# A change to a kernel

A Trainium2 kernel in Tile. Each change is traced through the code before it is run; then its result is given, and at the end why.

## The inputs

From the reference program:

~~~python
kernel_name = 'mk_conv_seq_d4_conv_nchw64_578b1a'
~~~

The reference program's inputs, by name, type and shape:

~~~text
x: float32 [4, 64, 64, 64]
L0_conv_dwh_w: float32 [64, 1, 3, 1]
L0_conv_dwh_b: float32 [64]
L0_conv_dww_w: float32 [64, 1, 1, 3]
L0_conv_dww_b: float32 [64]
L0_conv_conv_w: float32 [64, 64, 1, 1]
L0_conv_conv_b: float32 [64]
L0_conv_bn_g: float32 [64]
L0_conv_bn_b: float32 [64]
L0_conv_bn_m: float32 [64]
L0_conv_bn_v: float32 [64]
L0_conv_ln_g: float32 [64]
L0_conv_ln_b: float32 [64]
L0_conv_in_proj_w: float32 [256, 64]
L0_conv_convd_w: float32 [128, 1, 4]
L0_conv_convd_b: float32 [128]
L0_conv_x_proj_w: float32 [36, 128]
L0_conv_dt_proj_w: float32 [128, 4]
L0_conv_dt_proj_b: float32 [128]
L0_conv_A_log: float32 [128, 16]
L0_conv_Dp: float32 [128]
L0_conv_out_proj_w: float32 [64, 128]
L1_conv_hd_w: float32 [96, 64]
L1_conv_hm_in_w: float32 [384, 96]
L1_conv_hm_conv_w: float32 [192, 1, 4]
L1_conv_hm_conv_b: float32 [192]
L1_conv_hm_xproj_w: float32 [198, 192]
L1_conv_hm_dproj_w: float32 [192, 6]
L1_conv_hm_dproj_b: float32 [192]
L1_conv_hm_A_log: float32 [192, 96]
L1_conv_hm_D: float32 [192]
L1_conv_hm_out_w: float32 [96, 192]
L1_conv_hu_w: float32 [64, 96]
L1_conv_hn_gamma: float32 [64]
L1_conv_hn_beta: float32 [64]
L1_conv_hn_mean: float32 [64]
L1_conv_hn_var: float32 [64]
L1_conv_wd_w: float32 [96, 64]
L1_conv_wm_in_w: float32 [384, 96]
L1_conv_wm_conv_w: float32 [192, 1, 4]
L1_conv_wm_conv_b: float32 [192]
L1_conv_wm_xproj_w: float32 [198, 192]
L1_conv_wm_dproj_w: float32 [192, 6]
L1_conv_wm_dproj_b: float32 [192]
L1_conv_wm_A_log: float32 [192, 96]
L1_conv_wm_D: float32 [192]
L1_conv_wm_out_w: float32 [96, 192]
L1_conv_wu_w: float32 [64, 96]
L1_conv_wn_gamma: float32 [64]
L1_conv_wn_beta: float32 [64]
L1_conv_wn_mean: float32 [64]
L1_conv_wn_var: float32 [64]
L2_conv_w1: float32 [32, 64, 3, 3]
L2_conv_b1: float32 [32]
L2_conv_w2: float32 [9, 32, 1, 1]
L2_conv_b2: float32 [9]
L3_conv_in_proj_w: float32 [256, 64]
L3_conv_conv_w: float32 [128, 4]
L3_conv_conv_b: float32 [128]
L3_conv_x_proj_w: float32 [36, 128]
L3_conv_dt_proj_w: float32 [128, 4]
L3_conv_dt_proj_b: float32 [128]
L3_conv_A_log: float32 [128, 16]
L3_conv_D: float32 [128]
L3_conv_out_proj_w: float32 [64, 128]
L3_conv_proj_w: float32 [64, 64]
L3_conv_proj_b: float32 [64]
L3_conv_ln_g: float32 [64]
L3_conv_ln_b: float32 [64]
~~~

## The kernel

This version passes the check below. Parts that the changes do not touch are left out, as marked.

~~~python
import math
from collections import deque
from contextlib import ExitStack
import concourse.bass as bass
import concourse.tile as tile
from concourse import mybir
from concourse._compat import with_exitstack
from concourse.masks import make_identity
F32 = mybir.dt.float32
AF = mybir.ActivationFunctionType
ALU = mybir.AluOpType
AX = mybir.AxisListType
PSUM = bass.MemoryType.PSUM
# ... lines 14 to 16 left out
NB, C, H, W = 4, 64, 64, 64
HW = H * W
TOK = 512
NCH = HW // TOK
ROWS = TOK // W
DIN = 128
NST = 16
D1, N1 = 192, 96
DH = D1 // 2
QT = 256
QS = QT // 64
NQ = HW // QT
NTL = QT // 128
NT1 = HW // 128
NH = N1 // 2
GC = 48
UN = 8
NBK = N1 // UN
UC = 2 * D1
SPARE = 512 - UC
SHIFT = 18.0
LN_EPS = math.log(1e-6)
ATANH = (
    1.999999670871089,
    0.666760028445399,
# ... lines 42 to 56 stand in the diff
        nc = self.nc
        self.const = ctx.enter_context(tc.tile_pool(name="const", bufs=1))
        self.xp = ctx.enter_context(tc.tile_pool(name="xp", bufs=1))
        with tc.tile_pool(name="setup", bufs=1) as sp, tc.tile_pool(
# ... lines 61 to 68 stand in the diff
        )
    def ctile(self, shape, name):
        return self.const.tile(shape, F32, name=name, tag=name)
    def load(self, pool, name, shape):
        t = pool.tile(shape, F32, name=f"t_{name}", tag=f"t_{name}")
        self.nc.sync.dma_start(t, self.a[name])
        return t
    def rsqrt_eps(self, out, in_, eps, t):
        nc = self.nc
        nc.scalar.activation(out, in_, AF.Ln, bias=eps * 2.0**-46, scale=2.0**-46)
        nc.scalar.activation(out, out, AF.Exp, bias=self.unscale[0 : out.shape[0]], scale=-0.5)
# ... lines 80 to 108 stand in the diff
        for i in reversed(traced):
            if i.name == last.get("seen"):
                break
            new.append(i)
        for i in reversed(new):
            if i.engine in ENGINES:
                if i.engine in last:
                    self.tc.add_manual_dep(
                        i, last[i.engine].name,
                        mybir.DependencyInfo(
                            mybir.DependencyClass.NoSync, mybir.DependencyReason.DATA
                        ),
                        reason="in_order",
                    )
                last[i.engine] = i
        last["seen"] = traced[-1].name
    def mm(self, out, lhsT, rhs, start=True, stop=True):
        self.nc.tensor.matmul(out, lhsT=lhsT, rhs=rhs, start=start, stop=stop)
    def setup(self, sp, pp):
        nc = self.nc
        self.use_exp()
        self.unscale = self.ctile([128, 1], "unscale")
        nc.vector.memset(self.unscale, -23.0 * math.log(2.0))
        self.shift = self.ctile([128, 1], "shift")
        nc.vector.memset(self.shift, -SHIFT)
        self.ln_half = self.ctile([128, 1], "ln_half")
        nc.vector.memset(self.ln_half, -math.log(2.0))
        self.ln_eps = self.ctile([128, 1], "ln_eps")
        nc.vector.memset(self.ln_eps, LN_EPS)
        self.ident = ident = self.ctile([128, 128], "ident")
        make_identity(nc, ident)
        self.tri_in = ti = self.ctile([128, 128], "tri_in")
# ... lines 141 to 146 left out
        self.tri_after = ta = self.ctile([128, 128], "tri_after")
# ... lines 148 to 153 left out
        self.tri2 = t2 = self.ctile([128, 64], "tri2")
        nc.vector.tensor_tensor(t2, ti[:, 0:64], ti[:, 64:128], ALU.add)
# ... lines 156 to 159 left out
        nc.vector.tensor_tensor(
            m48, ident[0 : 64 + GC, 0:GC], ident[0 : 64 + GC, 64 : 64 + GC], ALU.add
        )
        self.mean64 = self.ctile([C, C], "mean64")
        nc.vector.memset(self.mean64, 1.0 / C)
        self.cen64 = self.ctile([C, C], "cen64")
        nc.vector.tensor_tensor(self.cen64, ident[0:C, 0:C], self.mean64, ALU.subtract)
        self.setup_l0(sp, pp)
        self.l1 = [self.setup_l1(sp, pp, d) for d in "wh"]
        self.l1_beta = self.ctile([C, 1], "l1_beta")
        nc.vector.tensor_tensor(self.l1_beta, self.l1[0]["beta"], self.l1[1]["beta"], ALU.add)
        self.l2_w1 = self.ctile([2 * C, 9, 32], "l2_w1")
        self.l2_b1 = self.ctile([C, 1], "l2_b1")
        self.l2_w2 = self.ctile([C, 2, 9], "l2_w2")
        nc.vector.memset(self.l2_w2, 0.0)
        self.l2_b2 = self.ctile([128, 9], "l2_b2")
        nc.sync.dma_start(self.l2_b2, self.a["l2_b2"].to_broadcast([128, 9]))
# ... lines 177 to 180 left out
        self.setup_l3(sp, pp)
    def bn_scale(self, out_s, out_b, g, b, m, v):
        nc = self.nc
        self.rsqrt_eps(out_s, v, 1e-5, out_b)
        nc.vector.scalar_tensor_tensor(out_s, out_s, -0.5, g, ALU.mult, ALU.mult)
        nc.vector.tensor_tensor(out_b, m, out_s, ALU.mult)
        nc.vector.tensor_tensor(out_b, b, out_b, ALU.subtract)
    def setup_mamba(self, sp, pp, n):
        nc = self.nc
        m = {}
        m["vec"] = vec = self.load(self.const, f"{n}_v128", [DIN, 7 + NST])
        m["A"] = A = self.ctile([DIN, NST], f"{n}_A")
        nc.scalar.activation(A, vec[:, 7:], AF.Exp)
        nc.vector.tensor_scalar(A, A, -1.0, None, ALU.mult)
        inx = self.load(sp, f"{n}_inx", [DIN, C])
        m["wk"] = wk = self.ctile([C, 4, DIN], f"{n}_wk")
        for k in range(4):
            wt = sp.tile([DIN, C], F32, name=f"{n}_wt{k}", tag="wt")
            nc.vector.tensor_scalar(wt, inx, vec[:, k : k + 1], None, ALU.mult)
            ps = pp.tile([128, 512], F32, name=f"{n}_pwk{k}", tag="ps")
            nc.tensor.transpose(ps[0:C, 0:DIN], wt, self.ident)
            nc.vector.tensor_copy(wk[:, k, :], ps[0:C, 0:DIN])
        m["wz"] = self.load(self.const, f"{n}_inz", [C, DIN])
        xdt = self.load(sp, f"{n}_xdt", [4, DIN])
        dtw = self.load(sp, f"{n}_dtw", [4, DIN])
        ps = pp.tile([128, 512], F32, name=f"{n}_pwdt", tag="ps")
# ... lines 207 to 213 stand in the diff
        nc = self.nc
        v = self.load(self.const, "l0_v64", [C, 15])
        col = lambda i: v[:, i : i + 1]
        cw = self.load(sp, "l0_conv", [C, C])
        taps = self.ctile([C, 5], "l0_taps")
        nc.vector.tensor_tensor(taps[:, 0:1], col(10), col(13), ALU.add)
        nc.vector.tensor_scalar(taps[:, 0:1], taps[:, 0:1], 1.0, None, ALU.add)
        for i, s in ((1, 9), (2, 11), (3, 12), (4, 14)):
            nc.vector.tensor_copy(taps[:, i : i + 1], col(s))
        self.l0_wt = self.ctile([C, 5, C], "l0_wt")
        for i in range(5):
            nc.vector.tensor_scalar(self.l0_wt[:, i, :], cw, taps[:, i : i + 1], None, ALU.mult)
        self.l0_s = self.ctile([C, 1], "l0_s")
        self.l0_b = self.ctile([C, 1], "l0_b")
        t = self.ctile([C, 2], "l0_t")
        nc.vector.tensor_tensor(t[:, 0:1], col(0), col(1), ALU.add)
        ps = pp.tile([128, 512], F32, name="l0_pb", tag="ps")
        self.mm(ps[0:C, 0:1], cw, t[:, 0:1])
        nc.vector.tensor_tensor(t[:, 1:2], ps[0:C, 0:1], col(2), ALU.add)
        nc.vector.tensor_tensor(t[:, 1:2], col(5), t[:, 1:2], ALU.subtract)
        self.bn_scale(self.l0_s, self.l0_b, col(3), col(4), t[:, 1:2], col(6))
        self.l0_g, self.l0_beta = self.ctile([C, 1], "l0_g"), col(8)
        nc.vector.tensor_scalar(self.l0_g, col(7), -0.5, None, ALU.mult)
        self.m0 = self.setup_mamba(sp, pp, "l0")
        self.l0_out = self.load(self.const, "l0_out", [DIN, C])
    def setup_l3(self, sp, pp):
        nc = self.nc
        v = self.load(self.const, "l3_v64", [C, 3])
        self.l3_g, self.l3_beta = self.ctile([C, 1], "l3_g"), v[:, 2:3]
        nc.vector.tensor_scalar(self.l3_g, v[:, 1:2], -0.5, None, ALU.mult)
        self.m3 = self.setup_mamba(sp, pp, "l3")
        nc.vector.memset(self.m3["state"], 0.0)
        ow = self.load(sp, "l3_out", [C, DIN])
        pw = self.load(sp, "l3_proj", [C, C])
        ps = pp.tile([128, 512], F32, name="l3_pp", tag="ps")
        self.mm(ps[:, 0:C], ow, pw)
        self.l3_p = self.ctile([DIN, C], "l3_p")
        nc.vector.tensor_copy(self.l3_p, ps[:, 0:C])
        mu = sp.tile([DIN, 1], F32, name="l3_mu")
        nc.vector.tensor_reduce(mu, self.l3_p, AX.X, ALU.add)
        nc.vector.tensor_scalar(mu, mu, 1.0 / C, None, ALU.mult)
        nc.vector.tensor_scalar(self.l3_p, self.l3_p, mu, None, ALU.subtract)
        ps = pp.tile([128, 512], F32, name="l3_pb", tag="ps")
        self.mm(ps[0:C, 0:1], self.cen64, v[:, 0:1])
        self.l3_pb = self.ctile([C, 1], "l3_pbc")
        nc.vector.tensor_copy(self.l3_pb, ps[0:C, 0:1])
        self.tail = self.ctile([C, 3], "tail")
        nc.vector.memset(self.tail, 0.0)
    def setup_l1(self, sp, pp, d):
# ... lines 263 to 266 left out
        ps = pp.tile([128, 512], F32, name=f"{n}_pin", tag="ps")
        P = slice(0, C) if d == "w" else slice(C, 2 * C)
        self.mm(ps[P, 0 : 2 * D1], hd, inw)
        w["wres"] = self.ctile([2 * C, D1], f"{n}_wres")[P]
        nc.vector.tensor_copy(w["wres"], ps[P, D1 : 2 * D1])
        cw = sp.tile([2 * C, 4, D1], F32, name=f"{n}_cw", tag="cw")[P]
        nc.sync.dma_start(cw, self.a[f"{n}_cw"].unsqueeze(0).to_broadcast([C, 4, D1]))
        w["wk"] = self.ctile([2 * C, 4, D1], f"{n}_wk")[P]
        for k in range(4):
            nc.vector.tensor_tensor(w["wk"][:, k, :], ps[P, 0:D1], cw[:, k, :], ALU.mult)
        w["cb"] = self.load(self.const, f"{n}_cb", [DH, 2])
        w["D"] = self.load(self.const, f"{n}_D", [DH, 2])
        xdt = self.load(sp, f"{n}_xdt", [6, D1])
        dtw = self.load(sp, f"{n}_dtw", [6, D1])
        w["wx"] = wx = self.ctile([DH, 2, D1], f"{n}_wx")
        for h in range(2):
            ps = pp.tile([128, 512], F32, name=f"{n}_pdt{h}", tag="ps")
            self.mm(ps[0:DH, 0:D1], xdt[:, h * DH : (h + 1) * DH], dtw)
            nc.vector.tensor_copy(wx[:, h, :], ps[0:DH, 0:D1])
        w["xbc"] = xbc = self.ctile([DH, 2, 2, N1 + 1], f"{n}_xbc")
        got = self.load(sp, f"{n}_xbc", [DH, 2, 2, N1])
        nc.vector.tensor_copy(xbc[:, :, :, 0:N1], got)
        nc.vector.tensor_copy(xbc[:, :, :, N1:], got[:, :, :, 0:1])
        w["dtb"] = self.ctile([128, D1], f"{n}_dtb")
        nc.sync.dma_start(w["dtb"], self.a[f"{n}_dtb"].to_broadcast([128, D1]))
        w["A"] = A = self.ctile([64 + GC, 2, N1], f"{n}_A")
        nc.vector.memset(A, 0.0)
        nc.sync.dma_start(A[0:GC], self.a[f"{n}_A"][0:GC])
        nc.sync.dma_start(A[64:], self.a[f"{n}_A"][GC:])
        nc.vector.tensor_scalar(A, A, -5.0, 5.0, ALU.max, ALU.min)
        nc.scalar.activation(A, A, AF.Exp)
        nc.vector.tensor_scalar(A, A, -1.0, -5.0, ALU.mult, ALU.max)
        bn = self.load(sp, f"{n}_bn", [C, 4])
        s = sp.tile([C, 1], F32, name=f"{n}_s", tag="s")
        w["beta"] = self.ctile([C, 1], f"{n}_beta")
        self.bn_scale(s, w["beta"], bn[:, 0:1], bn[:, 1:2], bn[:, 2:3], bn[:, 3:4])
        hu = self.load(sp, f"{n}_hu", [C, N1])
        nc.vector.tensor_scalar(hu, hu, s, None, ALU.mult)
        ps = pp.tile([128, 512], F32, name=f"{n}_phu", tag="ps")
        nc.tensor.transpose(ps[0:N1, 0:C], hu, self.ident[0:C, 0:C])
        huT = sp.tile([N1, C], F32, name=f"{n}_huT", tag="huT")
        nc.vector.tensor_copy(huT, ps[0:N1, 0:C])
        ow = self.load(sp, f"{n}_out", [N1, D1])
        w["wo"] = self.ctile([DH, 2, C], f"{n}_wo")
        for h in range(2):
            ps = pp.tile([128, 512], F32, name=f"{n}_pwo{h}", tag="ps")
# ... lines 313 to 486 stand in the diff
        nc.gpsimd.memset(x2[0:C], 0.0)
        with ExitStack() as ctx:
            p = {
                "A": ctx.enter_context(tc.tile_pool(name=f"b{b}_A", bufs=1)),
                "q": ctx.enter_context(tc.tile_pool(name=f"b{b}_q", bufs=2)),
                "u": ctx.enter_context(tc.tile_pool(name=f"b{b}_u", bufs=3)),
                "z": ctx.enter_context(tc.tile_pool(name=f"b{b}_z", bufs=2, space=PSUM)),
                "S": ctx.enter_context(tc.tile_pool(name=f"b{b}_S", bufs=1, space=PSUM)),
                "y": ctx.enter_context(tc.tile_pool(name=f"b{b}_y", bufs=1, space=PSUM)),
            }
            for d in range(2):
                self.scan1(b, d, p, x1, x2)
        return x2
    def scan1(self, b, d, p, x1, x2):
        nc, w = self.nc, self.l1[d]
        A3 = p["A"].tile([64 + GC, 2, N1 + 1, GC], F32, name=f"A3_{b}{d}", tag="A3")
        for x in range(2):
            for lo, hi in ((0, N1), (N1, N1 + 1)):
                shape = [64 + GC, hi - lo, GC]
                nc.vector.tensor_tensor(
                    A3[:, x, lo:hi],
                    w["A"][:, x, lo % N1 : lo % N1 + hi - lo].unsqueeze(2).to_broadcast(shape),
                    self.mask48.unsqueeze(1).to_broadcast(shape),
                    ALU.mult,
                )
        def tokens(q, k):
            i = q * QS
            return x1[d * C : (d + 1) * C, 3 + i : 3 + i + QS, k : k + W]
        def pre(q, cx):
            n = f"b{b}{d}_{q}"
            T = lambda shape, tag, **k: p["q"].tile(shape, F32, name=f"{n}_{tag}", tag=tag, **k)
            v = T([DH, 4, QT], "v", bufs=1)
            cx["us"] = us = T([DH, 4, QT], "us")
# ... lines 520 to 529 stand in the diff
            steps = []
            step = lambda me, *fs: steps.append((*(me or (None, None)), fs))
            STT = nc.vector.scalar_tensor_tensor
            half = lambda x: x.rearrange("p (b t) -> p b t", b=2)
            def conv(h):
                def mm(ps):
                    for i in range(2):
                        for k in range(4):
                            self.mm(
                                ps[0:DH, i, :], w["wk"][:, k, h * DH : (h + 1) * DH],
                                tokens(q, k)[:, 2 * i : 2 * i + 2], k == 0, k == 3,
                            )
                def ev(ps):
                    nc.vector.tensor_scalar(
                        half(v[:, h]), ps[0:DH], w["cb"][:, h : h + 1], None, ALU.add
                    )
                return mm, ev
            def res(h):
                def mm(ps):
                    for i in range(2):
                        self.mm(
                            ps[0:DH, i, :], w["wres"][:, h * DH : (h + 1) * DH],
                            tokens(q, 3)[:, 2 * i : 2 * i + 2],
                        )
                return mm, lambda ps: nc.vector.tensor_copy(half(v[:, 2 + h]), ps[0:DH])
            def dt(i):
                def mm(ps):
                    for j in range(2):
                        for h in range(2):
                            self.mm(
                                ps[:, j, 0:DH], us[:, h, i * 128 : (i + 1) * 128],
                                w["wx"][:, h, j * DH : (j + 1) * DH], h == 0, h == 1,
                            )
                def ev(ps):
                    nc.vector.tensor_tensor(
                        half(dv[:, i]), ps[:, :, 0:DH], half(w["dtb"]), ALU.add
                    )
                return mm, ev
            def bc(i, x):
                def mm(ps):
                    for s in range(2):
                        t0 = i * 128 + s * 64
                        for h in range(2):
                            self.mm(
                                ps[64 * s : 64 * s + 64, x, 0:N1], us[:, h, t0 : t0 + 64],
                                w["xbc"][:, h, x, s : s + N1].rearrange("p (i t) -> p t i", t=2),
                                h == 0, h == 1,
                            )
# ... lines 578 to 587 left out
                def mm(ps):
                    for h in range(2):
                        nc.tensor.transpose(
                            ps[:, h, 0:DH], us[:, h, i * 128 : (i + 1) * 128], self.ident[0:DH, 0:DH]
                        )
# ... lines 593 to 597 left out
            def after(i):
                def mm(ps):
                    for x in range(2):
                        for j in range(2):
                            c = (2 * x + j) * GC
                            self.mm(
                                ps[64 * j : 64 * j + 64, x, :], dl[:, i, c : c + 64], self.tri_after
                            )
                return mm, lambda ps: nc.vector.tensor_copy(cx["T"][i], ps[0 : 64 + GC])
            def gate(x):
                hs = slice(2 * x, 2 * x + 2)
                return (
                    lambda: nc.scalar.activation(us[:, hs], v[:, hs], AF.Sigmoid),
                    lambda: nc.vector.tensor_tensor(us[:, hs], v[:, hs], us[:, hs], ALU.mult),
                )
            def first():
                nc.gpsimd.memset(dl[:, :, D1:], 0.0)
                nc.scalar.activation(u, dv, AF.Abs)
                nc.scalar.activation(u, u, AF.Sigmoid, bias=self.ln_half, scale=-1.0)
                nc.scalar.activation(s2, u, AF.Square)
                nc.scalar.activation(po, u, AF.Square, scale=ATANH[3] ** 0.5)
# ... lines 619 to 642 left out
        def post(q, i, cx, yt):
# ... lines 644 to 650 left out
            def skip(ps):
                sl = slice(i * 128, (i + 1) * 128)
# ... lines 653 to 675 left out
            if i == NTL - 1:
                gate = lambda: nc.vector.tensor_tensor(yg, yg, us[:, 2:4], ALU.mult)
                steps += [(None, None, (gate,)), (out, into, ())]
            return steps
        def bank(k):
            return p["S"].tile([128, 2, 512], F32, name=f"b{b}{d}_u{k}_S", tag="S")
        def now(steps):
# ... lines 683 to 692 left out
        blocks, zs, S, ys = {}, {}, {}, {}
# ... lines 694 to 701 left out
        def expand(k):
# ... lines 703 to 705 left out
            P = slice(kb * UN // 2, (kb + 1) * UN // 2)
# ... lines 707 to 715 left out
            for s in range(2):
                for j in range(2):
                    rows, n0 = slice(64 * j, 64 * j + GC), kb * UN + s
# ... lines 719 to 751 left out
        def scan(k):
            t, bk, kb, u = where(k)
            e, _, tB, _ = blocks[bk]
            ps = S[k] = bank(k)
            for j in range(2):
                i = 2 * u + j
                for s, t in ((0, 0), (1, 0), (0, 1), (1, 1)):
                    rows, h = slice(64 * s, 64 * s + 64), t ^ s
                    self.mm(
                        ps[64 * h : 64 * h + 64, t, j * D1 : (j + 1) * D1], tB[rows, t, i, :],
                        e[rows, t, i, :],
                    )
# ... lines 764 to 767 left out
        def collect(k):
# ... lines 769 to 771 left out
            _, r, _, dC = blocks[bk]
            first, last = kb == 0 and u == 0, kb == NBK - 1 and u == 1
            if first:
                ys[t] = p["y"].tile([128, 2, 512], F32, name=f"{n}_y", tag="y")
            for j in range(2 * u, 2 * u + 2):
                for h, x in ((0, 0), (1, 0), (0, 1), (1, 1)):
                    rows, s = slice(64 * h, 64 * h + 64), x ^ h
# ... lines 779 to 803 left out
        last = {"seen": nc.cur_bb.bb.instructions[-1].name}
        for k in range(nu):
            q, at = divmod(k, per)
# ... lines 807 to 832 left out
        now([st for _, st in ways])
    def layer2(self, b, x2):
        nc, tc = self.nc, self.tc
        x3 = self.xp.tile([C, HW + 3], F32, name=f"x3_{b}", tag="xb")
        nc.gpsimd.tensor_copy(x3[:, 0:3], self.tail)
        nc.scalar.copy(x2[C:, 0 : H // 2 + 2, :], x2[0:C, H // 2 :, :])
        with ExitStack() as ctx:
            sp = ctx.enter_context(tc.tile_pool(name=f"c{b}_s", bufs=2))
            ps = ctx.enter_context(tc.tile_pool(name=f"c{b}_ps", bufs=4, space=PSUM))
            pb = ctx.enter_context(tc.tile_pool(name=f"c{b}_pb", bufs=4, space=PSUM))
            rows = lambda x: x.rearrange("p (r w) -> p r w", w=W)
            pick = sp.tile([18, 9, 2 * C], F32, name=f"pick{b}", tag="pick", bufs=1)
# ... lines 845 to 852 left out
            def weights(c):
                n = f"c{b}_{c}"
                p1 = ps.tile([128, TOK], F32, name=f"{n}_p1", tag="ps")
                for k in range(9):
                    for h in range(2):
                        P = slice(h * C, (h + 1) * C)
# ... lines 859 to 865 left out
                p2 = ps.tile([128, TOK], F32, name=f"{n}_p2", tag="ps")
# ... lines 867 to 872 left out
                st = sp.tile([128, 8], F32, name=f"{n}_st", tag="st")
                wide = st.unsqueeze(2).to_broadcast([128, 8, 9])
# ... lines 875 to 887 left out
                p3 = ps.tile([128, TOK], F32, name=f"{n}_p3", tag="ps")
# ... lines 889 to 896 left out
            def filtered(c, wT):
# ... lines 898 to 901 left out
                    pk = pb.tile([128, TOK], F32, name=f"{n}_pk{k}", tag="pb")
# ... lines 903 to 907 left out
                for h in range(2):
                    P = slice(h * C, (h + 1) * C)
                    t0 = 3 + c * TOK + h * HW // 2
# ... lines 911 to 986 left out
~~~

## The check

Each version is built for the chip and then run in the instruction-level simulator with its race detector on. The run must end, and the outputs must be finite and agree with the reference within bounds. A version can fail by a data race, a semaphore race, a deadlock, NaN or inf, wrong values, a read of memory that it has not written, or a refusal by the build. The simulator fills memory that was never written with NaN and refuses most reads of bytes that still belong to an earlier tile. Tile gives a tile its slot at its first write; tiles of one tag take their slots in the order in which the code first writes them, while other ready work may be reordered; a deadlock over slots is found when the kernel is built. The race detector takes semaphore waits and drains, with what follows from them, as order. Queue order serves between TensorE's matmuls and transposes, except in the row-tile case below; on another engine it does not order a compute instruction's write after an earlier compute instruction's read, whatever the distance. It also counts as data races, when nothing orders them, two engines on one PSUM bank and 32-partition quadrant, reads included; two matmuls from different row tiles of one tiling mode into one bank and quadrant; and two Pool instructions in which different Q7 cores both read or both write the same 16 partitions, the cores being counted from each operand's start partition. A wait on an engine's compute instruction covers its earlier compute instructions. Most reads of SBUF or PSUM bytes last written under another tensor's name are refused, padding included.

## Change 1, to the kernel above

~~~diff
--- before.py
+++ after.py
@@ -42,15 +42,6 @@
     0.3958946159878695,
     0.3422605061875253,
 )
-LOG1P = (
-    0.9999987483024597,
-    -0.4998696446418762,
-    0.3310944736003876,
-    -0.23503851890563965,
-    0.1492237150669098,
-    -0.0664016604423523,
-    0.014140978455543518,
-)
 class Net:
     def __init__(self, ctx, tc, a):
         self.tc, self.nc, self.a = tc, tc.nc, a
@@ -61,8 +52,12 @@
             name="setup_ps", bufs=2, space=PSUM
         ) as pp:
             self.setup(sp, pp)
+        self.use_exp()
+        self.mambas("a", 0, None, None)
         for b in range(NB):
-            self.image(b)
+            x2 = self.layer1(b, self.x1)
+            self.use_exp()
+            self.mambas(f"d{b}", b + 1, b, self.layer2(b, x2))
     def use_exp(self):
         self.tc.keep_in_program_order(
             self.nc.scalar.preload_act_table_set("natural_log_exp_and_others")
@@ -80,29 +75,6 @@
         nc.scalar.activation(t, out, AF.Square)
         nc.vector.scalar_tensor_tensor(t, in_, eps, t, ALU.add, ALU.mult)
         nc.vector.scalar_tensor_tensor(out, t, 3.0, out, ALU.subtract, ALU.mult)
-    def silu(self, out, v, t):
-        nc = self.nc
-        nc.scalar.activation(t, v, AF.Abs)
-        nc.scalar.activation(t, t, AF.Exp, scale=-1.0)
-        nc.scalar.activation(t, t, AF.Ln, bias=1.0)
-        nc.vector.scalar_tensor_tensor(t, v, 0.0, t, ALU.min, ALU.subtract)
-        nc.scalar.activation(t, t, AF.Exp)
-        nc.vector.tensor_tensor(out, v, t, ALU.mult)
-    def softplus_steps(self, out, v, u, p):
-        nc = self.nc
-        def first():
-            nc.scalar.activation(u, v, AF.Abs)
-            nc.scalar.activation(u, u, AF.Exp, scale=-1.0)
-        def second():
-            nc.vector.tensor_scalar(p, u, LOG1P[6], LOG1P[5], ALU.mult, ALU.add)
-            nc.vector.tensor_tensor(p, p, u, ALU.mult)
-            for c in LOG1P[4:1:-1]:
-                nc.vector.scalar_tensor_tensor(p, p, c, u, ALU.add, ALU.mult)
-        def third():
-            for c in LOG1P[1::-1]:
-                nc.vector.scalar_tensor_tensor(p, p, c, u, ALU.add, ALU.mult)
-            nc.vector.scalar_tensor_tensor(out, v, 0.0, p, ALU.max, ALU.add)
-        return [first, second, third]
     def in_order(self, last):
         traced = self.nc.cur_bb.bb.instructions
         new = []
@@ -207,7 +179,15 @@
         self.mm(ps[:, 0:DIN], xdt, dtw)
         m["wdt"] = self.ctile([DIN, DIN], f"{n}_wdt")
         nc.vector.tensor_copy(m["wdt"], ps[:, 0:DIN])
-        m["xbc"] = self.load(self.const, f"{n}_xbc", [DIN, 2 * NST])
+        xbc = self.load(sp, f"{n}_xbc", [DIN, 2 * NST])
+        m["x4"] = x4 = self.ctile([DIN, 4, 32], f"{n}_x4")
+        nc.vector.memset(x4, 0.0)
+        nc.vector.tensor_copy(
+            x4[:, :, 0 : NST // 2].rearrange("p (x t) j -> p x t j", t=2),
+            xbc.rearrange("p (x j t) -> p x t j", x=2, t=2),
+        )
+        m["D"] = self.ctile([DIN, DIN], f"{n}_D")
+        nc.vector.tensor_scalar(m["D"], self.ident, vec[:, 6:7], None, ALU.mult)
         m["state"] = self.ctile([DIN, NST], f"{n}_state")
         return m
     def setup_l0(self, sp, pp):
@@ -313,174 +293,296 @@
             self.mm(ps[0:DH, 0:C], ow[:, h * DH : (h + 1) * DH], huT)
             nc.vector.tensor_copy(w["wo"][:, h, :], ps[0:DH, 0:C])
         return w
-    def image(self, b):
-        self.use_exp()
-        x1 = self.layer0(b)
-        x2 = self.layer1(b, x1)
-        self.use_exp()
-        x3 = self.layer2(b, x2)
-        self.layer3(b, x3)
-    def mamba_pools(self, ctx, n):
-        tc = self.tc
-        p = {}
-        p["w"] = ctx.enter_context(tc.tile_pool(name=f"{n}_w", bufs=1))
-        p["s"] = ctx.enter_context(tc.tile_pool(name=f"{n}_s", bufs=2))
-        p["n"] = ctx.enter_context(tc.tile_pool(name=f"{n}_n", bufs=3))
-        p["bc"] = ctx.enter_context(tc.tile_pool(name=f"{n}_bc", bufs=4, space=PSUM))
-        p["ps"] = ctx.enter_context(tc.tile_pool(name=f"{n}_ps", bufs=4, space=PSUM))
-        return p
-    def mamba_bcast(self, p, m, n):
-        t = p["w"].tile([DIN, 2 * NST, DIN], F32, name=f"{n}_xb", tag="xb")
-        self.nc.vector.tensor_copy(t, m["xbc"].unsqueeze(2).to_broadcast([DIN, 2 * NST, DIN]))
-        return t
-    def mamba_front(self, p, m, src, n):
+    def mambas(self, n, b0, b3, x3):
+        nc, tc = self.nc, self.tc
+        with ExitStack() as ctx:
+            p = {}
+            for k, bufs in (("w", 1), ("s", 2), ("n", 2)):
+                p[k] = ctx.enter_context(tc.tile_pool(name=f"{n}_{k}", bufs=bufs))
+            p["ps"] = ctx.enter_context(tc.tile_pool(name=f"{n}_ps", bufs=1, space=PSUM))
+            jobs = self.layer3(b3, x3, p) if b3 is not None else []
+            if b0 < NB:
+                jobs += self.layer0(b0, p)
+            for _, f in jobs[0]["front"]:
+                f()
+            last = {"seen": nc.cur_bb.bb.instructions[-1].name}
+            sums = before = None
+            self.spread(p, jobs[0], 0, 0)
+            for job, after in zip(jobs, jobs[1:] + [None]):
+                places = [[] for _ in range(17)]
+                for at, f in after["front"] if after else ():
+                    places[at].append(f)
+                for at, f in before["post"] if before else ():
+                    late = before["m"] is self.m3 and after is not None and after["m"] is self.m0
+                    places[at + 5 if late and at > 1 else at].append(f)
+                sums = self.scan(p, job, after, places, sums, last)
+                before = job
+            sums()
+            for _, f in before["post"]:
+                f()
+            if b3 is not None and b0 == NB:
+                return
+            self.x1 = jobs[-1]["x1"]()
+    def spread(self, p, job, x, i):
+        ps = p["ps"].tile([DIN, 2, TOK], F32, name=f"{job['n']}_bc{x}{i}", tag=f"bc{x}")
+        for t in range(2):
+            r = 64 * x + 32 * t
+            pick = self.ident[r : r + 8, r + i : r + i + 1].to_broadcast([8, DIN])
+            self.mm(ps[:, t, :], pick, job["bc"][r : r + 8])
+        job["ps", x] = ps
+    def scan(self, p, job, after, places, sums, last):
+        nc, m, n = self.nc, job["m"], job["n"]
+        xc, dl, wx = job["xc"], job["dl"], job["wx"]
+        wide = wx.unsqueeze(1).to_broadcast([DIN, 2, TOK])
+        def decay(i):
+            a = p["n"].tile([DIN, 2, TOK], F32, name=f"{n}_a{i}", tag="a")
+            for t in range(2):
+                j = 2 * i + t
+                nc.scalar.activation(a[:, t, :], dl, AF.Exp, scale=m["A"][:, j : j + 1])
+            return a
+        a = decay(0)
+        for i in range(NST // 2):
+            T = lambda tag: p["n"].tile([DIN, 2, TOK], F32, name=f"{n}_{tag}{i}", tag=tag)
+            self.spread(p, job, 1, i)
+            if i == 1:
+                job["y"] = p["ps"].tile([DIN, TOK], F32, name=f"{n}_y", tag="y")
+                self.mm(job["y"], m["D"], xc, True, False)
+            if sums:
+                sums()
+            g, h, o = T("g"), T("h"), T("o")
+            nc.vector.tensor_tensor(g, job["ps", 0], wide, ALU.mult)
+            now, a = a, decay(i + 1) if i + 1 < NST // 2 else None
+            for f in places[2 * i]:
+                f()
+            for t in range(2):
+                st = m["state"][:, 2 * i + t : 2 * i + t + 1]
+                nc.vector.tensor_tensor_scan(
+                    h[:, t, :], now[:, t, :], g[:, t, :], st, ALU.mult, ALU.add
+                )
+            nc.gpsimd.tensor_copy(m["state"][:, 2 * i : 2 * i + 2], h[:, :, TOK - 1])
+            if i + 1 < NST // 2:
+                self.spread(p, job, 0, i + 1)
+            elif after:
+                self.spread(p, after, 0, 0)
+            for f in places[2 * i + 1]:
+                f()
+            nc.vector.tensor_tensor(o, job["ps", 1], h, ALU.mult)
+            def sums(i=i, o=o):
+                for t in range(2):
+                    self.mm(
+                        job["y"], self.ident, o[:, t, :], False, i == NST // 2 - 1 and t == 1
+                    )
+            if i == NST // 2 - 1:
+                for f in places[16]:
+                    f()
+            self.in_order(last)
+        return sums
+    def mamba_front(self, p, job, src, at):
+        nc, m, n = self.nc, job["m"], job["n"]
+        vec, t = m["vec"], {}
+        S = lambda tag, *k: p["s"].tile([DIN, *k, TOK], F32, name=f"{n}_{tag}", tag=tag)
+        P = lambda tag: p["ps"].tile([DIN, TOK], F32, name=f"{n}_{tag}", tag="ps")
+        act, STT = nc.scalar.activation, nc.vector.scalar_tensor_tensor
+        def conv():
+            t["pc"] = P("pc")
+            for k in range(4):
+                self.mm(t["pc"], m["wk"][:, k, :], src(k), k == 0, k == 3)
+        def conv_out():
+            t["v"] = S("v", 2)
+            act(t["v"][:, 0, :], t["pc"], AF.Identity, bias=vec[:, 4:5])
+        def gate():
+            t["pz"] = P("pz")
+            self.mm(t["pz"], m["wz"], src(3))
+            nc.scalar.copy(t["v"][:, 1, :], t["pz"])
+        def silu1():
+            t["t"] = S("t", 2)
+            act(t["t"], t["v"], AF.Abs)
+            act(t["t"], t["t"], AF.Exp, scale=-1.0)
+            act(t["t"], t["t"], AF.Ln, bias=1.0)
+        def silu2():
+            STT(t["t"], t["v"], 0.0, t["t"], ALU.min, ALU.subtract)
+            act(t["t"], t["t"], AF.Exp)
+        def silu3():
+            s = S("sl", 2)
+            nc.vector.tensor_tensor(s, t["v"], t["t"], ALU.mult)
+            job["xc"], job["sz"] = s[:, 0, :], s[:, 1, :]
+            t["pd"] = P("pd")
+            self.mm(t["pd"], m["wdt"], job["xc"])
+        def soft1():
+            t["dv"], t["u"], t["q"] = S("dv"), S("u"), S("q")
+            act(t["dv"], t["pd"], AF.Identity, bias=vec[:, 5:6])
+            act(t["u"], t["dv"], AF.Abs)
+            act(t["u"], t["u"], AF.Exp, scale=-1.0)
+            act(t["q"], t["u"], AF.Ln, bias=2.0)
+            act(t["q"], t["q"], AF.Exp, scale=-1.0)
+        def rows():
+            pr = P("pr")
+            self.mm(pr, m["x4"].rearrange("p r j -> p (r j)"), job["xc"])
+            job["bc"] = S("bc")
+            nc.scalar.copy(job["bc"], pr)
+        def soft2():
+            nc.vector.tensor_tensor(t["q"], t["u"], t["q"], ALU.mult)
+            job["dl"] = S("dl")
+            act(t["u"], t["q"], AF.Square)
+            act(job["dl"], t["q"], AF.Square, scale=ATANH[3] ** 0.5)
+        def soft3():
+            dl = job["dl"]
+            for c, f in ((ATANH[2], t["u"]), (ATANH[1], t["u"]), (ATANH[0], t["q"])):
+                STT(dl, dl, c, f, ALU.add, ALU.mult)
+            STT(dl, t["dv"], 0.0, dl, ALU.max, ALU.add)
+            job["wx"] = S("wx")
+            nc.vector.tensor_tensor(job["wx"], dl, job["xc"], ALU.mult)
+        return list(
+            zip(at, (conv, conv_out, gate, silu1, silu2, silu3, soft1, rows, soft2, soft3))
+        )
+    def norm(self, p, n, t, bias, scale, at):
         nc = self.nc
-        vec = m["vec"]
-        pc = p["ps"].tile([DIN, TOK], F32, name=f"{n}_pc", tag="ps")
-        for k in range(4):
-            self.mm(pc, m["wk"][:, k, :], src(k), k == 0, k == 3)
-        v = p["s"].tile([DIN, 2, TOK], F32, name=f"{n}_v", tag="v")
-        nc.scalar.activation(v[:, 0, :], pc, AF.Identity, bias=vec[:, 4:5])
-        pz = p["ps"].tile([DIN, TOK], F32, name=f"{n}_pz", tag="ps")
-        self.mm(pz, m["wz"], src(3))
-        nc.scalar.copy(v[:, 1, :], pz)
-        t = p["s"].tile([DIN, 2, TOK], F32, name=f"{n}_t", tag="t")
-        s = p["s"].tile([DIN, 2, TOK], F32, name=f"{n}_sl", tag="sl")
-        self.silu(s, v, t)
-        xc, sz = s[:, 0, :], s[:, 1, :]
-        pd = p["ps"].tile([DIN, TOK], F32, name=f"{n}_pd", tag="ps")
-        self.mm(pd, m["wdt"], xc)
-        dv = p["s"].tile([DIN, TOK], F32, name=f"{n}_dv", tag="dv")
-        nc.vector.tensor_scalar(dv, pd, vec[:, 5:6], None, ALU.add)
-        u = p["s"].tile([DIN, TOK], F32, name=f"{n}_u", tag="u")
-        q = p["s"].tile([DIN, TOK], F32, name=f"{n}_q", tag="q")
-        dl = p["s"].tile([DIN, TOK], F32, name=f"{n}_dl", tag="dl")
-        for step in self.softplus_steps(dl, dv, u, q):
-            step()
-        wx = p["s"].tile([DIN, TOK], F32, name=f"{n}_wx", tag="wx")
-        nc.vector.tensor_tensor(wx, dl, xc, ALU.mult)
-        return xc, dl, wx, sz
-    def mamba_scan(self, p, m, xb, f, n):
-        nc = self.nc
-        xc, dl, wx, sz = f
-        y = p["s"].tile([DIN, TOK], F32, name=f"{n}_y", tag="y")
-        nc.gpsimd.tensor_scalar(y, xc, m["vec"][:, 6:7], None, ALU.mult)
-        for i in range(NST):
-            pb = p["bc"].tile([DIN, TOK], F32, name=f"{n}_pb{i}", tag="bc")
-            self.mm(pb, xb[:, i, :], xc)
-            pq = p["bc"].tile([DIN, TOK], F32, name=f"{n}_pq{i}", tag="bc")
-            self.mm(pq, xb[:, NST + i, :], xc)
-            a = p["n"].tile([DIN, TOK], F32, name=f"{n}_a{i}", tag="a")
-            nc.scalar.activation(a, dl, AF.Exp, scale=m["A"][:, i : i + 1])
-            g = p["n"].tile([DIN, TOK], F32, name=f"{n}_g{i}", tag="g")
-            nc.vector.tensor_tensor(g, pb, wx, ALU.mult)
-            h = p["n"].tile([DIN, TOK], F32, name=f"{n}_h{i}", tag="h")
-            st = m["state"][:, i : i + 1]
-            nc.vector.tensor_tensor_scan(h, a, g, st, ALU.mult, ALU.add)
-            nc.gpsimd.tensor_copy(st, h[:, TOK - 1 : TOK])
-            o = p["n"].tile([DIN, TOK], F32, name=f"{n}_o{i}", tag="o")
-            nc.vector.tensor_tensor(o, pq, h, ALU.mult)
-            nc.gpsimd.tensor_tensor(y, y, o, ALU.add)
-        yz = p["s"].tile([DIN, TOK], F32, name=f"{n}_yz", tag="yz")
-        nc.vector.tensor_tensor(yz, y, sz, ALU.mult)
-        return yz
-    def layer0(self, b):
+        def root():
+            t["st"] = p["s"].tile([C, TOK], F32, name=f"{n}_st", tag="st")
+            nc.scalar.activation(
+                t["sq"], t["pv"], AF.Ln, bias=1e-5 * 2.0**-46, scale=2.0**-46
+            )
+            nc.scalar.activation(t["sq"], t["sq"], AF.Exp, bias=self.unscale[0:C], scale=-0.5)
+            nc.scalar.activation(t["st"], t["sq"], AF.Square)
+        def newton():
+            STT = nc.vector.scalar_tensor_tensor
+            STT(t["st"], t["pv"], 1e-5, t["st"], ALU.add, ALU.mult)
+            STT(t["sq"], t["st"], 3.0, t["sq"], ALU.subtract, ALU.mult)
+            if bias is None:
+                nc.vector.tensor_tensor(t["sq"], t["x"], t["sq"], ALU.mult)
+            else:
+                STT(t["sq"], t["x"], bias, t["sq"], ALU.add, ALU.mult)
+        return list(zip(at, (root, newton)))
+    def layer0(self, b, p):
         nc = self.nc
         xin = self.xp.tile([C, H + 2, W + 2], F32, name=f"xin{b}", tag="xa")
         nc.gpsimd.memset(xin, 0.0)
         for r in range(0, H, 16):
             nc.sync.dma_start(xin[:, 1 + r : 17 + r, 1 : W + 1], self.a["x"][b, :, r : r + 16, :])
-        x1 = self.xp.tile([2 * C, H + 3, W + 3], F32, name=f"x1_{b}", tag="xb")
-        nc.gpsimd.memset(x1, 0.0)
+        hn = p["w"].tile([C, HW + 3], F32, name=f"hn{b}", tag="hn")
+        nc.gpsimd.memset(hn[:, 0:3], 0.0)
         nc.vector.memset(self.m0["state"], 0.0)
-        with ExitStack() as ctx:
-            p = self.mamba_pools(ctx, f"a{b}")
-            xb = self.mamba_bcast(p, self.m0, f"a{b}")
-            hn = p["w"].tile([C, HW + 3], F32, name=f"hn{b}", tag="hn")
-            nc.gpsimd.memset(hn[:, 0:3], 0.0)
-            def front(c):
-                n = f"a{b}_{c}"
-                r0 = c * ROWS
-                ps = p["ps"].tile([128, TOK], F32, name=f"{n}_px", tag="ps")
-                for i, (dy, dx) in enumerate(((1, 1), (0, 1), (2, 1), (1, 0), (1, 2))):
-                    self.mm(
-                        ps[0:C], self.l0_wt[:, i, :],
-                        xin[:, r0 + dy : r0 + dy + ROWS, dx : dx + W], i == 0, i == 4,
-                    )
-                seq = p["s"].tile([C, TOK], F32, name=f"{n}_seq", tag="seq")
-                nc.scalar.activation(seq, ps[0:C], AF.Relu, bias=self.l0_b, scale=self.l0_s)
-                pm = p["ps"].tile([128, TOK], F32, name=f"{n}_pm", tag="ps")
-                self.mm(pm[0:C], self.cen64, seq)
-                sq = p["s"].tile([C, TOK], F32, name=f"{n}_sq", tag="sq")
-                nc.scalar.activation(sq, pm[0:C], AF.Square)
-                pv = p["ps"].tile([128, TOK], F32, name=f"{n}_pv", tag="ps")
-                self.mm(pv[0:C], self.mean64, sq)
-                t = p["s"].tile([C, TOK], F32, name=f"{n}_st", tag="st")
-                self.rsqrt_eps(sq, pv[0:C], 1e-5, t)
-                nc.vector.tensor_tensor(sq, pm[0:C], sq, ALU.mult)
-                t0 = c * TOK
-                nc.vector.tensor_scalar(
-                    hn[:, 3 + t0 : 3 + t0 + TOK], sq, self.l0_g, self.l0_beta, ALU.mult, ALU.add
-                )
-                f = self.mamba_front(p, self.m0, lambda k: hn[:, t0 + k : t0 + k + TOK], n)
-                return seq, f
-            nxt = front(0)
-            for c in range(NCH):
-                seq, f = nxt
-                if c + 1 < NCH:
-                    nxt = front(c + 1)
-                yz = self.mamba_scan(p, self.m0, xb, f, f"a{b}_{c}")
-                po = p["ps"].tile([128, TOK], F32, name=f"a{b}_{c}_po", tag="ps")
-                self.mm(po[0:C], self.l0_out, yz)
-                r0 = 3 + c * ROWS
+        kept = []
+        def x1():
+            if not kept:
+                x = self.xp.tile([2 * C, H + 3, W + 3], F32, name=f"x1_{b}", tag="xb")
+                nc.gpsimd.memset(x[:, 0:3, :], 0.0)
+                nc.gpsimd.memset(x[:, 3:, 0:3], 0.0)
+                kept.append(x)
+            return kept[0]
+        def chunk(c):
+            n = f"a{b}_{c}"
+            r0, t0 = c * ROWS, c * TOK
+            t = {}
+            job = {"m": self.m0, "n": n, "x1": x1}
+            S = lambda tag: p["s"].tile([C, TOK], F32, name=f"{n}_{tag}", tag=tag)
+            P = lambda name, tag: p["ps"].tile([128, TOK], F32, name=f"{n}_{name}", tag=tag)[0:C]
+            taps = ((0, 1, 1), (1, 0, 1), (2, 2, 1), (3, 1, 0), (4, 1, 2))
+            def cross(part):
+                def f():
+                    if part == 0:
+                        t["px"] = P("px", "ps")
+                    for i, dr, dc in taps[3 * part : 3 * part + 3]:
+                        self.mm(
+                            t["px"], self.l0_wt[:, i, :],
+                            xin[:, r0 + dr : r0 + dr + ROWS, dc : dc + W], i == 0, i == 4,
+                        )
+                return f
+            def relu():
+                job["seq"] = p["s"].tile([C, TOK], F32, name=f"{n}_seq", tag="seq", bufs=3)
+                nc.scalar.activation(
+                    job["seq"], t["px"], AF.Relu, bias=self.l0_b, scale=self.l0_s
+                )
+                t["x"] = P("pm", "pl")
+                self.mm(t["x"], self.cen64, job["seq"])
+            def square():
+                t["sq"] = S("sq")
+                nc.scalar.activation(t["sq"], t["x"], AF.Square)
+                t["pv"] = P("pv", "pv")
+                self.mm(t["pv"], self.mean64, t["sq"])
+            def scaled():
+                nc.scalar.activation(
+                    hn[:, 3 + t0 : 3 + t0 + TOK], t["sq"], AF.Identity,
+                    bias=self.l0_beta, scale=self.l0_g,
+                )
+            (_, root), (_, newton) = self.norm(p, n, t, None, None, (0, 0))
+            job["front"] = [
+                (0, cross(0)), (1, cross(1)), (2, relu), (3, square), (4, root), (5, newton),
+                (5, scaled),
+            ] + self.mamba_front(
+                p, job, lambda k: hn[:, t0 + k : t0 + k + TOK], (6, 7, 8, 8, 10, 11, 12, 13, 14, 15)
+            )
+            def out1():
+                t["yz"] = p["s"].tile([DIN, TOK], F32, name=f"{n}_yz", tag="yz")
+                nc.vector.tensor_tensor(t["yz"], job["y"], job["sz"], ALU.mult)
+            def out2():
+                t["po"] = P("po", "ps")
+                self.mm(t["po"], self.l0_out, t["yz"])
+            def out3():
+                here = x1()[0:C, 3 + r0 : 3 + r0 + ROWS, 3 : 3 + W]
                 nc.vector.tensor_tensor(
-                    x1[0:C, r0 : r0 + ROWS, 3 : 3 + W],
-                    po[0:C].rearrange("p (r w) -> p r w", w=W),
-                    seq.rearrange("p (r w) -> p r w", w=W),
-                    ALU.add,
+                    here, t["po"].rearrange("p (r w) -> p r w", w=W),
+                    job["seq"].rearrange("p (r w) -> p r w", w=W), ALU.add,
                 )
                 nc.gpsimd.tensor_copy(
-                    x1[C:, 3 : 3 + W, r0 : r0 + ROWS],
-                    x1[0:C, r0 : r0 + ROWS, 3 : 3 + W].rearrange("p r w -> p w r"),
-                )
-        return x1
-    def layer3(self, b, x3):
+                    x1()[C:, 3 : 3 + W, 3 + r0 : 3 + r0 + ROWS], here.rearrange("p r w -> p w r")
+                )
+            job["post"] = [(1, out1), (2, out2), (4, out3)]
+            return job
+        return [chunk(c) for c in range(NCH)]
+    def layer3(self, b, x3, p):
         nc = self.nc
-        with ExitStack() as ctx:
-            p = self.mamba_pools(ctx, f"d{b}")
-            xb = self.mamba_bcast(p, self.m3, f"d{b}")
-            def front(c):
-                t0 = c * TOK
-                return self.mamba_front(
-                    p, self.m3, lambda k: x3[:, t0 + k : t0 + k + TOK], f"d{b}_{c}"
-                )
-            nxt = front(0)
-            for c in range(NCH):
-                f = nxt
-                if c + 1 < NCH:
-                    nxt = front(c + 1)
-                n = f"d{b}_{c}"
-                yz = self.mamba_scan(p, self.m3, xb, f, n)
-                po = p["ps"].tile([128, TOK], F32, name=f"{n}_po", tag="ps")
-                self.mm(po[0:C], self.l3_p, yz)
-                sq = p["s"].tile([C, TOK], F32, name=f"{n}_sq", tag="sq")
-                nc.scalar.activation(sq, po[0:C], AF.Square, bias=self.l3_pb)
-                pv = p["ps"].tile([128, TOK], F32, name=f"{n}_pv", tag="ps")
-                self.mm(pv[0:C], self.mean64, sq)
-                t = p["s"].tile([C, TOK], F32, name=f"{n}_st", tag="st")
-                self.rsqrt_eps(sq, pv[0:C], 1e-5, t)
+        def chunk(c):
+            n = f"d{b}_{c}"
+            t0 = c * TOK
+            t = {}
+            job = {"m": self.m3, "n": n}
+            S = lambda tag: p["s"].tile([C, TOK], F32, name=f"{n}_{tag}", tag=tag)
+            P = lambda name, tag: p["ps"].tile([128, TOK], F32, name=f"{n}_{name}", tag=tag)[0:C]
+            job["front"] = self.mamba_front(
+                p, job, lambda k: x3[:, t0 + k : t0 + k + TOK], (4, 5, 6, 6, 8, 9, 10, 11, 12, 13)
+            )
+            def out1():
+                t["yz"] = p["s"].tile([DIN, TOK], F32, name=f"{n}_yz", tag="yz")
+                nc.vector.tensor_tensor(t["yz"], job["y"], job["sz"], ALU.mult)
+            def out2():
+                t["x"] = P("po", "pl")
+                self.mm(t["x"], self.l3_p, t["yz"])
+            def square():
+                t["sq"] = S("sq")
+                nc.scalar.activation(t["sq"], t["x"], AF.Square, bias=self.l3_pb)
+            def mean():
+                t["pv"] = P("pv", "pv")
+                self.mm(t["pv"], self.mean64, t["sq"])
+            def silu1():
+                t["so"] = S("so")
+                nc.scalar.activation(
+                    t["sq"], t["sq"], AF.Identity, bias=self.l3_beta, scale=self.l3_g
+                )
+                nc.scalar.activation(t["st"], t["sq"], AF.Abs)
+                nc.scalar.activation(t["st"], t["st"], AF.Exp, scale=-1.0)
+                nc.scalar.activation(t["st"], t["st"], AF.Ln, bias=1.0)
+            def silu2():
                 nc.vector.scalar_tensor_tensor(
-                    sq, po[0:C], self.l3_pb, sq, ALU.add, ALU.mult
-                )
-                nc.vector.tensor_scalar(sq, sq, self.l3_g, self.l3_beta, ALU.mult, ALU.add)
-                o = p["s"].tile([C, TOK], F32, name=f"{n}_so", tag="so")
-                self.silu(o, sq, t)
-                t0 = c * TOK
+                    t["st"], t["sq"], 0.0, t["st"], ALU.min, ALU.subtract
+                )
+                nc.scalar.activation(t["st"], t["st"], AF.Exp)
+            def silu3():
+                o = t["so"]
+                nc.vector.tensor_tensor(o, t["sq"], t["st"], ALU.mult)
                 nc.gpsimd.tensor_tensor(o, o, x3[:, 3 + t0 : 3 + t0 + TOK], ALU.add)
                 nc.sync.dma_start(
                     self.a["out"][b].rearrange("c h w -> c (h w)")[:, t0 : t0 + TOK], o
                 )
-            nc.gpsimd.tensor_copy(self.tail, x3[:, HW : HW + 3])
+                if c == NCH - 1:
+                    nc.gpsimd.tensor_copy(self.tail, x3[:, HW : HW + 3])
+            job["post"] = [
+                (1, out1), (2, out2), (3, square), (4, mean),
+                *self.norm(p, n, t, self.l3_pb, None, (5, 7)),
+                (7, silu1), (9, silu2), (11, silu3),
+            ]
+            return job
+        return [chunk(c) for c in range(NCH)]
     def layer1(self, b, x1):
         nc, tc = self.nc, self.tc
         x2 = self.xp.tile([2 * C, H + 2, W + 2], F32, name=f"x2_{b}", tag="xa")
@@ -520,10 +622,9 @@
             cx["yg"] = T([DH, 2, QT], "yg", bufs=1)
             dv = T([128, NTL, D1], "dv", bufs=1)
             u = T([128, NTL, D1], "du", bufs=1)
-            s2 = T([128, NTL, D1], "ds", bufs=1)
             po = T([128, NTL, D1], "dp", bufs=1)
             dl = T([128, NTL, D1 + 16], "dl")
-            d0 = dl[:, :, 0:D1]
+            d0 = s2 = dl[:, :, 0:D1]
             cx["w"] = wt = T([128, NTL, D1], "wt")
             cx["BC"] = BC = T([128, NTL, 5, NH], "BC")
             cx["T"] = [T([64 + GC, 2, 128], "T", bufs=2 * NTL) for _ in range(NTL)]
~~~

### Trace

1. Hunks in order.
   - LOG1P goes. `image` is replaced by `mambas` calls around `layer1` and `layer2`.
   - `silu` and `softplus_steps` go.
   - `setup_mamba` gains `x4` [128,4,32] and the diagonal `D` [128,128], and `xbc` moves to the setup pool.
   - `mambas`, `spread`, `scan`, `mamba_front`, `norm`, `layer0` and `layer3` become placed jobs. SBUF pools are w(1), s(2), n(2). PSUM tags are bc0, bc1, y, ps, pl, pv, with bufs=1.
   - `layer1` drops tag "ds" and aliases `s2` onto `dl[:, :, 0:D1]`.

2. PSUM space. bc0 and bc1 are [128,2,512] F32, two banks each, and y, ps, pl and pv take one each. The total is 8 of 8 banks. It fits, because the setup, layer1 and layer2 pools are closed by their `with` blocks.

3. SBUF in the merged phase.
   - xp: 17.4 + 18.0 KB.
   - s: v, t and sl at 4 KiB, ten tags at 2 KiB, times two gives 64, plus seq 3×2 = 70 KiB.
   - n: 4×4×2 = 32 KiB. w: hn 16.4 KB.
   - That is about 154 KB plus constants of a few tens of KB, below 208 KiB. The old 16 KiB `xb` is gone.

4. Does the row picking deliver the right B and C? `x4` group g=2x+t, column j takes `xbc` column 16x+2j+t. `rows` writes 128 output rows, row 32g+j. `spread` uses r=64x+32t and `self.ident[r : r + 8, r + i : r + i + 1]`, which is one only on partition r+i. So state 2i+t is picked: i=0,t=1 gives row 32 (state 1), and i=7,t=1,x=1 gives row 103 (column 31). `memset(x4, 0.0)` covers columns 8 to 31. Values are right.

5. Row tiles. K=8 operands start at 0, 32, 64 and 96, all legal starts by the Trainium skill's page "TensorE: Matmul & The Clock Gate". Do two row tiles meet in one bank? t=0 and t=1 go to `ps[:, t, :]`, separate 2 KiB banks, and x chooses another tag. Each bank sees one row tile throughout. The next round writes the bank only after VectorE's g or o multiply has released the tile. No conflict.

6. The y group. In trip i=1 `self.mm(job["y"], m["D"], xc, True, False)` precedes `sums()` of trip 0. Each later trip adds two products, and the last pair comes in trip 0 of the next scan, before place 1 where `out1` reads y. The new y is first written in trip 1, after that read. The bank holds no other group, so `first_mm` clears nothing foreign, as the skill's "PSUM — Partial Sum Buffer" requires. The count is 1+16 matmuls, with stop at i=7,t=1.

7. Tag "ps" with one slot.
   - l0 to l0: px places 0 to 2. Place 2 holds relu first, then `out2`, so po runs 2 to 4. pc 6-7, pz 8, pd 11-12, pr 13. No overlap.
   - m3 to m3: the front holds pc 4-5, pz 6, pd 9-10, pr 11. Posts use pl 2-7 and pv 4-7.
   - Transition: `late` is true in scan d7 (before d6, after a0) and in scan a0 (before d7, after a1). Posts become 1,7,8,9,10,12,12,14,16. The front has pl 2-5 and pv 3-5; the posts have pl 7-12 and pv 9-12. Index 16 exists in 17 lists and is run in trip 7.

   No single-slot tag is asked for while its holder still waits for a later traced reader.

8. Double slots. Is sl overwritten early? Job k takes it at place 11 (or 9) of scan k-1 and its last reader is `out1` in scan k+1, place 1. Job k+2 writes at place 11 of scan k+1. For seq, job k lasts to place 4 of scan k+1 and k+2 starts at place 2, so three live tiles meet `bufs=3`. For a, `now` and decay(i+1) are two. For o, trip i+1 writes after `sums()` of trip i was issued, with two slots. dl, wx and bc end inside their own scan.

9. Availability of names. `spread(p, after, 0, 0)` comes in trip 7 and needs bc from `rows` at 13 or 11. It is there. `wx` is made at 15 or 13, before the next scan fetches it. The first job's front runs whole beforehand. The final `before["post"]` runs after `sums()`.

10. The xb slot: x1_{b+1} follows x3_b. Could x1 be written while x3 is still needed? The last x3 reads are silu3 of d7 and the tail copy, at place 16 of scan a0. `x1()` is first called by out3 of a0, at place 4 of scan a1. No cycle, and `in_order` agrees per engine. The tail is written before the next `layer2`.

11. x1 coverage. The memsets take rows 0-2 and rows 3-66 at columns 0-2. Eight chunks fill rows 3-66, columns 3-66, in the lower half, and the transposed copy fills the upper half. `tokens` reads rows 3 to 66, columns 0 to 66. All are written. Pool memsets and copies touch disjoint bytes.

12. Arithmetic. q=1/(2+u) by exp(-ln), then q·u, u=q², dl=A3·q². Three steps give A0q+A1q³+A2q⁵+A3q⁷, which is log1p(u), and max(dv,0) is added. The norm keeps the -0.5 in `l3_g` and `l0_g`. `bias=2.0` is a float, of the same form as `eps * 2.0**-46`. How the builder handles that float is not printed.

13. States. `gpsimd.tensor_copy(m["state"][:, 2 * i : 2 * i + 2], h[:, :, TOK - 1])` follows both scans, and the next read is a scan later. The m0 memset comes per image before its jobs. m3 carries on as before. Scan and multiply operands all start at partition 0, and each VectorE op has at most one PSUM tensor.

14. layer1 alias. `first` writes s2 and po from u, and s2 now lies in dl's columns 0-191, while `memset(dl[:, :, D1:])` takes 192-207. Whether any step reads s2 after d0 is written stands in lines 619-642, left out. Nothing printed shows it, and a softplus ending that writes d0 last would be sound.

15. Weighing. No fault was found on the printed lines. The riskiest new access is x1's first write into x3's slot, closed by place 16 preceding the x1 call at place 4 of the following scan. Residual doubts are the float bias 2.0, the operand start at partition 96 and the unseen use of s2. The forecast is a pass.

Verdict before the run: it passes the check (chance of passing: 80 in 100).

### Result

The version passed the check. It also gave the right result on a Trainium2 chip.

## Why change 1 passed

A near version deadlocked:

~~~text
DeadlockException: Deadlock detected!
Tile x2_0_2233 (needed by I-2234, InstMemset from kernel.py::589) is waiting for a slot of tag 'xa' of pool 'xp' (bufs=1); all of that tag's slots are held by xin0_425.
Tile a0_2_seq_761 (needed by I-762, InstActivation from kernel.py::493) is waiting for a slot of tag 'seq' of pool 'a_s' (bufs=2); all of that tag's slots are held by a0_0_seq_440, a0_1_seq_541.
Tile x3_0_52286 (needed by I-52287, InstTensorCopy from kernel.py::938) is waiting for a slot of tag 'xb' of pool 'xp' (bufs=1); all of that tag's slots are held by x1_0_794.
If the tiles on a line above must be live at the same time, raise bufs= for their tag or give some of them another tag.
[cut]
~~~

From that version to this one:

~~~diff
--- before.py
+++ after.py
@@ -490,5 +490,5 @@
                 return f
             def relu():
-                job["seq"] = S("seq")
+                job["seq"] = p["s"].tile([C, TOK], F32, name=f"{n}_seq", tag="seq", bufs=3)
                 nc.scalar.activation(
                     job["seq"], t["px"], AF.Relu, bias=self.l0_b, scale=self.l0_s
~~~

The tightest place is the `seq` tile of a layer0 job. Its `relu` runs at place 2 of the scan before its own. It is last read in `out3`, at place 4 of the scan after its own.

In the scan of job k+1, place 2 therefore writes the tile of k+2. The tile of k+1 is live, and the tile of k still waits for `out3` two places later. Three tiles of one tag are live at once, and `tag="seq", bufs=3` gives them three slots.

The near version used `S("seq")`, which takes the pool's two. Its message says so: `a0_2_seq_761` (I-762, an activation) waits while `a0_0_seq_440` and `a0_1_seq_541` hold all slots. Here k is 0. The reader that would free the first tile is traced after the waiting write. `relu` also issues the `cen64` matmul, on which the rest of that front depends. `self.in_order(last)` ties each engine's instructions to traced order, so later work likely cannot overtake.

The message's other lines, `x2_0` waiting for `xin0` and `x3_0` for `x1_0`, are likely consequences: those holders cannot be released while layer0 is stuck.

The rule is the task's slot rule: a slot is given at first write, tiles of one tag in code order. The message confirms it. The deadlock is found at build, so that version gives no program for a chip.

The trace in hindsight. The forecast was right. Step 8 decided it: `seq` of job k lasts to place 4 of scan k+1, k+2 starts at place 2, "three live tiles meet `bufs=3`". The near version's message names exactly those tiles. Step 15 ranked x1's write into x3's slot as riskiest; its places 16 and 4 recount correctly, but the evidenced tight spot is `seq`. The pass settles the float bias 2.0 and the operand start at partition 96 for this kernel, in the build and on the chip. It also settles that the `s2` alias gives right values, though step 14 rested on left-out lines.

To carry over. When straight-line stages are split into placed jobs that overlap across scans, count for each tag the tiles between first write and last traced access, with the order inside a scan, and compare that with its `bufs`.
